# A change to a kernel

A Trainium2 kernel in raw Bass. Each change is traced through the code before it is run; then its result is given, and at the end why.

## The inputs

The reference program's inputs, by name, type and shape:

~~~text
x: float32 [8, 512, 256]
cond_1024: float32 [8, 256]
mask_BxS_bk1: bool [8, 512]
L0_cond_Wq: float32 [256, 256]
L0_cond_bq: float32 [256]
L0_cond_Wk: float32 [256, 256]
L0_cond_bk: float32 [256]
L0_cond_Wv: float32 [256, 256]
L0_cond_bv: float32 [256]
L0_cond_Wo: float32 [256, 256]
L0_cond_bo: float32 [256]
L0_cond_Wln1: float32 [256, 512]
L0_cond_bln1: float32 [512]
L0_cond_Wln2: float32 [256, 512]
L0_cond_bln2: float32 [512]
L0_cond_W1: float32 [256, 1024]
L0_cond_b1: float32 [1024]
L0_cond_W2: float32 [1024, 256]
L0_cond_b2: float32 [256]
L1_cond_W_mod: float32 [256, 1536]
L1_cond_b_mod: float32 [1536]
L1_cond_W_qkv: float32 [256, 3072]
L1_cond_W_out: float32 [1024, 256]
L1_cond_b_out: float32 [256]
L1_cond_W1: float32 [256, 1024]
L1_cond_b1: float32 [1024]
L1_cond_W2: float32 [1024, 256]
L1_cond_b2: float32 [256]
L2_cond_qkv_w: float32 [768, 256]
L2_cond_qkv_b: float32 [768]
L2_cond_proj_w: float32 [256, 256]
L2_cond_proj_b: float32 [256]
L2_cond_fc1_w: float32 [1024, 256]
L2_cond_fc1_b: float32 [1024]
L2_cond_fc2_w: float32 [256, 1024]
L2_cond_fc2_b: float32 [256]
L2_cond_ada_w: float32 [1536, 256]
L2_cond_ada_b: float32 [1536]
L3_cond_norm1_w: float32 [256]
L3_cond_norm1_b: float32 [256]
L3_cond_norm2_w: float32 [256]
L3_cond_norm2_b: float32 [256]
L3_cond_adaln1_W: float32 [256, 768]
L3_cond_adaln1_b: float32 [768]
L3_cond_adaln2_W: float32 [256, 768]
L3_cond_adaln2_b: float32 [768]
L3_cond_in_proj_W: float32 [256, 1024]
L3_cond_conv_w: float32 [512, 1, 4]
L3_cond_conv_b: float32 [512]
L3_cond_x_proj_W: float32 [512, 80]
L3_cond_dt_proj_W: float32 [16, 512]
L3_cond_dt_proj_b: float32 [512]
L3_cond_A_log: float32 [512, 32]
L3_cond_Dp: float32 [512]
L3_cond_out_proj_W: float32 [512, 256]
L3_cond_w1: float32 [256, 384]
L3_cond_w2: float32 [256, 384]
L3_cond_w3: float32 [384, 256]
~~~

## The kernel

This version passes the check below. Parts that the changes do not touch are left out, as marked.

~~~python
import concourse.bass as bass
from concourse import mybir
import math
from contextlib import ExitStack
from dataclasses import dataclass
FP32 = mybir.dt.float32
FP32R = mybir.dt.float32r
BF16 = mybir.dt.bfloat16
U8 = mybir.dt.uint8
ALU = mybir.AluOpType
ACT = mybir.ActivationFunctionType
AX = mybir.AxisListType
P = 128
B, T, D = 8, 512, 256
TT = T // P
DC = D // P
# ... lines 17 to 24 left out
HD = 16
# ... lines 26 to 28 left out
DI = 2 * D
IC = DI // P
NS = 32
DTR = D // 16
NJ = 2
HB = P // NJ
DTL = NS
TAPS = 4
HID = (int(2 / 3 * 2 * D) + 63) // 64 * 64
HC = HID // P
# ... lines 39 to 50 left out
    def at(self, name, n):
        lacking = self.lacking.get(name, 0) if self.batch == B - 1 else 0
        return self.of[name], self.batch * self.each.get(name, 0) - lacking + n
# ... lines 54 to 59 left out
        self.end = [end for _, end, _ in regions]
# ... lines 61 to 103 left out
    def transpose(self, nc, pe, ident, c, to):
        if c == 0:
            pe.wait_ge(*self.S.at("xn", TT))
        for t in range(TT):
            last = nc.tensor.transpose(to[:, t * P:(t + 1) * P], self.xn[:, t, c * P:(c + 1) * P], ident[:, :])
        last.then_inc(self.S["hT_filled"], 1)
# ... lines 110 to 124 left out
        self.S, self.ident, self.half, self.eps = S, ident, half, eps
# ... lines 126 to 133 left out
    def stats(self, nc, dve, x, n):
        S = self.S
        for t in range(TT):
            nc.vector.bn_stats(self.st[:, n, t, :], x[:, t, :]).then_inc(S["stats"], 1)
        dve.wait_ge(*S.at("stats", TT * (n + 1)))
        for t in range(TT):
            nc.vector.bn_aggr(self.mv[:, n, t, :], self.st[:, n, t, :]).then_inc(S["aggr"], 1)
    def scaled(self, nc, dve, x, n):
        S = self.S
        dve.wait_ge(*S.at("rstd", n + 1))
        if n or S.batch:
            dve.wait_ge(*S.at("hT_filled", DC * n))
        for t in range(TT):
            nc.vector.tensor_scalar(self.xn[:, t, :], x[:, t, :], self.mv[:, n, t, 0:1], self.rs[:, n, t:t + 1],
                                    ALU.subtract, ALU.mult).then_inc(S["xn"], 1)
    def gpsimd(self, nc, pool, n):
        S = self.S
# ... lines 151 to 155 left out
    def tensor(self, nc, pe, n, banks):
        S = self.S
        pe.wait_ge(*S.at("xn", TT * (n + 1)))
        for c in range(DC):
            for t in range(TT):
                last = nc.tensor.transpose(banks[c][:, t * P:(t + 1) * P], self.xn[:, t, c * P:(c + 1) * P],
                                           self.ident[:, :])
            last.then_inc(S["hT_filled"], 1)
    def scalar(self, nc, act, n, banks, hT, cur, scale, shift):
        S = self.S
        for c in range(DC):
            act.wait_ge(*S.at("hT_filled", DC * n + c + 1))
            nc.scalar.activation(hT[:, c, :], banks[c], ACT.Identity, bias=cur[:, shift + c:shift + c + 1],
                                 scale=cur[:, scale + c:scale + c + 1]).then_inc(S["hT"], 1)
class NormAhead:
    def __init__(self, norm, consts, sb, hT, mod0, n_mod, scale, shift):
        self.norm, self.x, self.mod, self.hT = norm, consts["x"], consts["mod"], hT
        self.mod0, self.n_mod, self.scale, self.shift = mod0, n_mod, scale, shift
        self.cur = sb("cur_ahead", [P, n_mod], FP32)
# ... lines 175 to 179 left out
    def scaled(self, nc, dve, b, n):
        self.norm.scaled(nc, dve, self.of(b), n)
# ... lines 182 to 184 left out
    def stats(self, nc, dve, b, n):
        self.take_columns(nc, dve, b)
        self.norm.stats(nc, dve, self.of(b), n)
    def scalar(self, nc, act, n, banks):
        act.wait_ge(self.norm.S["cur_ahead"], 1)
        self.norm.scalar(nc, act, n, banks, self.hT, self.cur, self.scale, self.shift)
# ... lines 191 to 207 left out
        self.S, self.mod, self.columns = S, mod, columns
# ... lines 209 to 235 left out
        nc.vector.tensor_tensor(x, x, tmp[:, k, :, :], ALU.add).then_inc(S["res"], 1)
    dve.wait_ge(*S.at("res", 2 * steps * (n + 1)))
AHEAD_AT = 5
def mlp_tensor(nc, pe, S, banks, hT, w1, w2, g, norm, ahead=None):
# ... lines 240 to 270 left out
        self.mod, self.ident, self.ones = consts["mod"], consts["ident"], consts["ones"]
# ... lines 272 to 371 left out
def narrow_attention_layer(nc, consts, io, tag, mod0, eps, masked, pool_of, regions):
    ident, ones, mod = consts["ident"], consts["ones"], consts["mod"]
    x = consts["x"]
    gated = masked
# ... lines 376 to 378 left out
        scale1, shift1, gate1, scale2, shift2, gate2 = DC, 0, 2 * DC, 4 * DC, 3 * DC, 5 * DC
    else:
        scale1, shift1, gate1, scale2, shift2, gate2 = 0, DC, None, 2 * DC, 3 * DC, None
# ... lines 382 to 391 left out
    QK_BANKS, V_BANKS, UP_BANKS = (7, 6, 0, 1), (2, 3), (4, 5, 2, 3)
    RES_STEPS = 3 if gated else 2
# ... lines 394 to 397 left out
    if True:
# ... lines 399 to 406 left out
        cur = sb("cur", [P, n_mod], FP32)
# ... lines 408 to 424 left out
        psum = consts["psum"]
        bank = [psum[:, n, :] for n in range(8)]
# ... lines 427 to 430 left out
        S = Semaphores(pool_of, LN_SEMS + [
            "load", "ones", "ones_in", "late", "cur", "gate_out", "gate_rows", "qk_filled", "v_filled", "qk", "part1", "rest", "part2",
            "part3", "v", "parts_out0", "parts_out1", "parts_out2", "parts_out3", "stacks0", "stacks1", "valid_in",
            "mask_in", "max_filled", "max_taken", "max_high", "max_low", "max_turned", "max_rows", "st_filled",
            "exp", "av", "oT", "turned", "rec", "normed", "oT_norm", "y_filled", "res", "up_filled", "gelu",
            "down_filled", "mlp_out", "mlp_res"], {
# ... lines 437 to 446 left out
        norm = Norm(sb, S, ident, consts["half"], eps)
        hT, hT_mlp = sb("hT", [P, DC, T], FP32), sb("hT_mlp", [P, DC, T], FP32)
# ... lines 449 to 505 left out
        def take_qk(dve, m, banks=QK_BANKS):
# ... lines 507 to 523 left out
        def take_v(dve, k, banks=V_BANKS):
# ... lines 525 to 536 left out
        def project_qk(pe, m, banks=QK_BANKS):
# ... lines 538 to 542 left out
        def project_v(pe, k, banks=V_BANKS):
# ... lines 544 to 797 left out
                    nc.vector.tensor_copy(cur[:, :], mod[:, b, mod0:mod0 + n_mod]).then_inc(S["cur"], 1)
# ... lines 799 to 1019 left out
        def body(following):
            F_of = lambda b: following if b == B - 1 else None
            with nc.Block() as block:
# ... lines 1023 to 1043 left out
                def _(pe):
# ... lines 1045 to 1050 left out
def wide_attention_layer(nc, consts, io, tag, mod0, eps, pool_of, regions):
    ident, ones, mod, x = consts["ident"], consts["ones"], consts["mod"], consts["x"]
    shift1, scale1, gate1, shift2, scale2, gate2 = (k * DC for k in range(6))
    n_mod = 6 * DC
    PAIRS = H // 2
    UNITS = PAIRS * TT
# ... lines 1057 to 1066 left out
    RES_STEPS = 3
    if True:
# ... lines 1069 to 1075 left out
        cur = sb("cur", [P, n_mod], FP32)
# ... lines 1077 to 1084 left out
        psum = consts["psum"]
        bank = [psum[:, n, :] for n in range(8)]
        S = Semaphores(pool_of, LN_SEMS + [
            "load", "late", "cur", "gate_out", "gate_rows", "proj_filled", "proj", "st_filled", "neg_max", "exp", "rec",
            "normed", "tr_filled0", "tr_filled1", "probs_T0", "probs_T1", "av", "oT", "y_filled", "res", "up_filled",
            "gelu", "down_filled"], {
            "cur_ahead": 1, "stats": 2 * TT, "aggr": 2 * TT, "var_eps": 2, "rstd": 2, "xn": 2 * TT, "hT_filled": 2 * DC,
            "hT": 2 * DC, "cur": 1, "gate_rows": 16, "proj_filled": PROJ, "proj": PROJ,
# ... lines 1093 to 1095 left out
        norm = Norm(sb, S, ident, consts["half"], eps)
        hT, hT_mlp = sb("hT", [P, DC, T], FP32), sb("hT_mlp", [P, DC, T], FP32)
# ... lines 1098 to 1101 left out
        UP_BANKS = (2, 3, 4, 5)
# ... lines 1103 to 1187 left out
        first = First(
            S=S, load=load, sync=nothing, rstd=lambda pool: norm.gpsimd(nc, pool, 0),
            stats=lambda dve: ahead.stats(nc, dve, 0, 0), scaled=lambda dve: ahead.scaled(nc, dve, 0, 0),
# ... lines 1191 to 1278 left out
        def scalar_batch(act, b, F):
# ... lines 1280 to 1289 left out
            for u in range(UNITS):
# ... lines 1291 to 1303 left out
                if u in AHEAD_AT_UNIT and more:
# ... lines 1305 to 1307 left out
                    nc.scalar.activation(hT[:, c, :], bank[PROJ_BANK], ACT.Identity,
                                         bias=ahead.cur[:, shift1 + c:shift1 + c + 1],
                                         scale=ahead.cur[:, scale1 + c:scale1 + c + 1]).then_inc(S["hT"], 1)
# ... lines 1311 to 1482 left out
        def body(following):
            F_of = lambda b: following if b == B - 1 else None
            with nc.Block() as block:
                @block.sync
                def _(sp):
# ... lines 1488 to 1491 left out
                def _(pool):
# ... lines 1493 to 1496 left out
                def _(dve):
# ... lines 1498 to 1501 left out
                def _(act):
# ... lines 1503 to 1506 left out
                def _(pe):
# ... lines 1508 to 1513 left out
def mamba_layer(nc, consts, io, tag, mod0, eps, store, store_half, pool_of, regions):
    ident, ones, mod, x = consts["ident"], consts["ones"], consts["mod"], consts["x"]
    shift1, scale1, gate1, shift2, scale2, gate2 = (k * DC for k in range(6))
    n_mod = 6 * DC
    PAD = TAPS - 1
    GROUPS = NS // NJ
    UNITS = 2 * GROUPS * IC
    OPS = TT * NJ
    DECAYS, HS, HCS, CS = 3, 3, 4, 4
    PAIRS_AHEAD = 6
# ... lines 1524 to 1530 stand in the diff
    DECAYED = DECAYS - 1
    STATS_AFTER, BIAS_AFTER, COLUMNS_AFTER, SCALED_AFTER = UNITS // 2, UNITS // 2 + 4, UNITS - 4, UNITS - 4
    CUR_AFTER = UNITS // 4
    SKEW = 2
    ROWS = DTL + 2 * NS
    dt_rows = (slice(0, DTL), slice(2 * NS, 2 * NS + DTL))
    c_rows = (slice(DTL, DTL + NS), slice(0, NS))
    b_rows = (slice(DTL + NS, DTL + 2 * NS), slice(NS, 2 * NS))
    x_cols = (slice(0, ROWS), slice(DTL, DTL + ROWS))
    half = lambda k: slice(HB * k, HB * (k + 1))
    def split(i):
        w, g, c = i // (GROUPS * IC), i // IC % GROUPS, i % IC
        return w, g, c
    if True:
        sb = Arena(nc, tag, regions)
        win = sb("win", [P, DC, 2 * DI], FP32)
        xpw = sb("xproj", [P, IC, DTL + ROWS], FP32)
        dtw = sb("dtw", [ROWS, DI], FP32)
        wout = sb("wout", [P, IC, D], FP32)
        w1, w2 = sb("w1", [P, DC, HID], FP32), sb("w2", [P, DC, HID], FP32)
        w3 = sb("w3", [P, HC, D], FP32)
        cw = sb("conv_w", [P, IC, TAPS], FP32)
        cb, dtb, dp = (sb(n, [P, IC], FP32) for n in ("conv_b", "dtb", "dp"))
        a_neg = sb("a_neg", [P, GROUPS, IC, 2], FP32)
        gather = sb("gather", [P, HB], FP32)
        cur = sb("cur", [P, n_mod], FP32)
        sz = sb("silu_z", [P, IC, T], FP32)
        y = sb("y", [P, IC, T], FP32)
        dtx_T = sb("dtx_T", [P, 2, TT, DI], FP32)
        b_T = sb("b_T", [P, 2, TT, NS], FP32)
        dt_rep = sb("dt_rep", [P, 2, IC, 2, T], FP32)
        mid_st, mid_mv = sb("mid_stats", [P, TT, 6], FP32), sb("mid_mean_var", [P, TT, 2], FP32)
        mid_ve, mid_rs, mid_bias = (sb(n, [P, TT], FP32) for n in ("mid_var_eps", "mid_rstd", "mid_bias"))
# ... lines 1564 to 1580 stand in the diff
        psum = consts["psum"]
# ... lines 1582 to 1590 stand in the diff
        norm = Norm(sb, S, ident, consts["half"], eps)
        hT = sb("hT", [P, DC, T], FP32)
        ahead = NormAhead(norm, consts, sb, hT, mod0, n_mod, scale1, shift1)
        dc = sb("dt_and_c", [ROWS, 2, T], FP32)
        gates = Gates(nc, tag, sb, S, mod, [mod0 + gate1, mod0 + gate2])
        hT_mlp = sb("hT_mlp", [P, DC, T], FP32)
        tmp = sb("res_tmp", [P, 2, 2, D], FP32)
        hid = sb("hid", [P, HC, T], FP32)
        xp = sb("x_padded", [P, IC, T + 2 * PAD], FP32)
        xs = sb("xs", [P, IC, 2, T], FP32)
        dt_all = sb("dt", [P, IC, 2, T], FP32)
        dtx_B = sb("dtx_B", [P, 2, TT, IC * 2, NJ, HB], FP32)
        decay = sb("decay", [P, DECAYS, 2, T], FP32)
        c_rep = sb("c_rep", [P, CS, T], FP32)
        h_buf = sb("h", [P, HS * 2 * T + SKEW], FP32)
        h = h_buf[:, SKEW:].rearrange("p (r s t) -> p r s t", r=HS, s=2)
        hc = sb("hc", [P, HCS, 2, T], FP32)
        mlp_tmp = hc[:, HCS - 1, :, :].rearrange("p s (t n) -> p s t n", n=D)
# ... lines 1609 to 1611 left out
        def load(sp):
# ... lines 1613 to 1617 left out
            sp.dma_start(xpw[:, :, c_rows[0]], xpv[:, :, DTR + NS:DTR + 2 * NS]).then_inc(S["load"], 16)
            sp.dma_start(xpw[:, :, b_rows[0]], xpv[:, :, DTR:DTR + NS]).then_inc(S["load"], 16)
            for w, col in ((0, 0), (1, ROWS)):
# ... lines 1621 to 1623 left out
        def late_sync(sp):
            for to, of in ((wout, "wout"), (w1, "w1"), (w2, "w2"), (w3, "w3")):
                sp.dma_start(to[:, :, :], io[tag + of].rearrange("(c p) n -> p c n", p=P)).then_inc(S["late"], 16)
        def gather_columns(dve):
            for k in range(2):
                nc.vector.tensor_copy(gather[half(k), :], ident[half(k), half(k)]).then_inc(S["gather"], 1)
        def negative_a(act):
            act.wait_ge(*S.at("load_a", 48))
            nc.scalar.activation(a_neg[:, :, :, :], a_neg[:, :, :, :], ACT.Exp).then_inc(S["a_neg"], 1)
            act.wait_ge(*S.at("a_neg", 1))
            nc.scalar.activation(a_neg[:, :, :, :], a_neg[:, :, :, :], ACT.Copy, scale=-1.0).then_inc(S["a_neg"], 1)
            act.wait_ge(*S.at("a_neg", 2))
# ... lines 1636 to 1641 stand in the diff
                                     dtx_T[:, w, t, :].rearrange("p (b d) -> p b d", d=HB), ACT.Copy,
                                     scale=b_T[:, w, t, NJ * g + j:NJ * g + j + 1]).then_inc(S["dtxB"], 1)
        def scale_last(k, ops):
            w, g, _ = split(k * IC)
            t = TT - 1
            for j in ops:
                nc.gpsimd.tensor_scalar(dtx_B[:, (k + 1) % 2, t, :, j, :],
# ... lines 1649 to 1654 stand in the diff
                nc.scalar.activation(decay[:, i % DECAYS, s, 1:T], dt_rep[:, w, c, s, 1:T], ACT.Exp,
                                     scale=a_neg[:, g, c, s:s + 1]).then_inc(S["decay"], 1)
        def c_of(i):
            return c_rep[:, i // IC % CS, :].unsqueeze(1).broadcast_to([P, 2, T])
        def fill_bx(i):
            k, c = i // IC, i % IC
            for s in range(2):
                for t in range(TT):
                    last = nc.tensor.transpose(
                        bx_psum(i)[:, s, t * P:(t + 1) * P],
# ... lines 1665 to 1672 stand in the diff
                for s in range(2):
                    for j in range(NJ):
                        sp.dma_start(dt_rep[half(j), :, c, s, :], dt_all[half(s), c, :, :]).then_inc(s_dt_rep[c], 16)
            sp.wait_ge(*S.at("c_out", 32))
# ... lines 1677 to 1683 left out
        def tail_gpsimd(pool):
            for k in range(2):
                pool.wait_ge(*S.at("aggr", 2 * (k + 1)))
                nc.gpsimd.tensor_scalar(norm.ve[:, 0, rows(k)], norm.mv[:, 0, rows(k), 1], eps, None, ALU.add)\
# ... lines 1688 to 1691 left out
        def tail_vector(dve, x_end):
            dve.wait_ge(*S.at("gate_rows", 16))
            for k in range(2):
                dve.wait_ge(*S.at("y_filled", k + 1))
                nc.vector.tensor_tensor(tmp[:, k, :, :], bank[4 + k].rearrange("p (t n) -> p t n", t=2),
                                        gates.rows[:, 0, :].unsqueeze(1).broadcast_to([P, 2, D]),
                                        ALU.mult).then_inc(S["res"], 1)
                dve.wait_ge(*S.at("res", RES_STEPS * k + 1))
                nc.vector.tensor_tensor(x_end[:, rows(k), :], x_end[:, rows(k), :], tmp[:, k, :, :],
                                        ALU.add).then_inc(S["res"], 1)
                dve.wait_ge(*S.at("res", RES_STEPS * (k + 1)))
                for t in (2 * k, 2 * k + 1):
                    nc.vector.bn_stats(norm.st[:, 0, t, :], x_end[:, t, :]).then_inc(S["stats"], 1)
                dve.wait_ge(*S.at("stats", 2 * (k + 1)))
# ... lines 1706 to 1718 left out
        def tail_scalar(act):
# ... lines 1720 to 1722 left out
            def take_rows(k):
                for c in range(DC):
                    act.wait_ge(*S.at("hT_filled", DC * k + c + 1))
                    nc.scalar.activation(hT_mlp[:, c, cols(k)], bank[c][:, cols(k)], ACT.Identity,
                                         bias=cur[:, shift2 + c:shift2 + c + 1],
                                         scale=cur[:, scale2 + c:scale2 + c + 1]).then_inc(S["hT"], 1)
# ... lines 1729 to 1739 left out
        def tail_tensor(pe):
            def transpose_rows(k):
                pe.wait_ge(*S.at("xn", 2 * (k + 1)))
                for c in range(DC):
# ... lines 1744 to 1746 left out
                    last.then_inc(S["hT_filled"], 1)
            def up_half(k, j):
                if j == 0:
                    pe.wait_ge(*S.at("hT", DC * (k + 1)))
                if k:
                    pe.wait_ge(*S.at("prod", j + 1))
                elif j == 2:
                    pe.wait_ge(*S.at("res", RES_STEPS + 1))
# ... lines 1755 to 1758 left out
                last.then_inc(S["up_filled"], 1)
# ... lines 1760 to 1764 left out
            for j in range(HC):
                up_half(1, j)
            for k in range(2):
                pe.wait_ge(*S.at("prod", HC * (k + 1)))
                for t in (2 * k, 2 * k + 1):
                    for j in range(HC):
                        last = nc.tensor.matmul(bank[k][:, (t % 2) * D:(t % 2 + 1) * D],
                                                hid[:, j, t * P:(t + 1) * P], w3[:, j, :],
                                                start=(j == 0), stop=(j == HC - 1))
                last.then_inc(S["down_filled"], 1)
        def between_gpsimd(pool, end, begin):
            if not begin:
                tail_gpsimd(pool)
                return
# ... lines 1779 to 1797 stand in the diff
                            dve.wait_ge(*S.at("tap0", 2 * c + w + 1))
                        else:
                            dve.wait_ge(*S.at("taps", 2 * ((TAPS - 1) * c + j - 2) + w + 1))
                        src = xp[:, c, j:j + T] if w == 0 else xp[:, c, T + 2 * PAD - 1 - j:2 * PAD - 1 - j:-1]
                        nc.vector.scalar_tensor_tensor(xs[:, c, w, :], src, cw[:, c, j:j + 1], xs[:, c, w, :],
# ... lines 1803 to 1849 stand in the diff
                    nc.scalar.activation(xs[:, c, w, :], src, ACT.Identity, bias=cb[:, c:c + 1],
                                         scale=cw[:, c, 0:1]).then_inc(S["tap0"], 1)
        def between_scalar(act, end, begin, nxt):
# ... lines 1853 to 1862 stand in the diff
            def silu_z(c):
                act.wait_ge(*S.at("in_filled", IC + c + 1))
                nc.scalar.activation(sz[:, c, :], bank[IN_BANKS[c]], ACT.Silu).then_inc(S["in_taken"], 1)
            def silu_x(c):
# ... lines 1867 to 1939 stand in the diff
            last.then_inc(S["in_filled"], 1)
        def between_tensor(pe, end, begin):
            if end:
                pe.wait_ge(*S.at("gated", IC))
                for t in range(TT):
# ... lines 1945 to 1948 left out
                    if t % 2:
                        last.then_inc(S["y_filled"], 1)
# ... lines 1951 to 1953 left out
            def project_x(c):
                pe.wait_ge(*S.at("xs", 2 * (c + 1)))
                for w in range(2):
                    last = nc.tensor.matmul(bank[DC_BANKS[w]][0:ROWS, :], xpw[:, c, x_cols[w]], xs[:, c, w, :],
                                            start=(c == 0), stop=(c == IC - 1))
                    if c == IC - 1:
                        last.then_inc(S["dc_filled"], 1)
            def project_dt(c):
# ... lines 1962 to 1971 stand in the diff
                    last = nc.tensor.matmul(dt_banks(c)[:, w, :], dtw[dt_rows[w], c * P:(c + 1) * P],
                                            dc[dt_rows[w], w, :], start=True, stop=True)
# ... lines 1974 to 2049 stand in the diff
            sp.dma_start(dp[:, :], io[tag + "dp"]).then_inc(S["load_a"], 16)
            sp.dma_start(a_neg[:, :, :, :].rearrange("p g c s -> p (g c s)"), io[tag + "alog"]).then_inc(S["load_a"], 16)
            between_sync(sp)
        def first_tensor_project(pe):
            pe.wait_ge(*S.at("load", 16 * LOADS))
            pe.wait_ge(*S.at("hT", DC))
            for m in range(IC):
                project_in(pe, m, FIRST_BANKS)
# ... lines 2058 to 2060 left out
        def first_scalar_end(act):
            act.wait_ge(*S.at("load_a", 48))
            between_scalar(act, False, True, 0)
        first = First(
            S=S, load=load, sync=first_sync, rstd=lambda pool: norm.gpsimd(nc, pool, 0),
            stats=lambda dve: ahead.stats(nc, dve, 0, 0), scaled=lambda dve: ahead.scaled(nc, dve, 0, 0),
            xn=norm.xn, hT=hT, cur=ahead.cur, scale=scale1, shift=shift1,
# ... lines 2068 to 2073 left out
        def sync_batch(sp, b):
            begin, x_of_b = about(b)
            if S.batch:
                sp.wait_ge(*S.at("dtxT_filled", 0))
            for k in range(UNITS // IC):
                if k == STORE_AT and b:
                    sp.wait_ge(*S.at("mlp_add", 0))
# ... lines 2081 to 2083 left out
                w, g, _ = split(k * IC)
# ... lines 2085 to 2121 left out
                    nc.gpsimd.tensor_tensor(x_half, x_half, mlp_tmp[:, k, :, :], ALU.add).then_inc(S["mlp_add"], 1)
# ... lines 2123 to 2142 left out
                    nc.gpsimd.tensor_copy(cur[:, :], mod[:, b, mod0:mod0 + n_mod]).then_inc(S["cur"], 1)
# ... lines 2144 to 2147 left out
        def vector_batch(dve, b):
# ... lines 2149 to 2161 left out
            def gate(c):
                dve.wait_ge(*S.at("y_sum", UNITS - IC + c + 1))
                nc.vector.tensor_tensor(sz[:, c, :], y_psum[:, c, :], sz[:, c, :], ALU.mult).then_inc(S["gated"], 1)
# ... lines 2165 to 2187 left out
        def scalar_batch(act, b):
# ... lines 2189 to 2204 left out
            for i in range(UNITS):
# ... lines 2206 to 2209 left out
                if i == SCALED_AFTER and begin:
                    act.wait_ge(*S.at("norm_bias", 2))
                    act.wait_ge(*S.at("bx_filled", UNITS - IC - FILLED))
                    for t in range(TT):
                        nc.scalar.activation(norm.xn[:, t, :], x[:, b + 1, t, :], ACT.Identity,
                                             bias=mid_bias[:, t:t + 1], scale=mid_rs[:, t:t + 1]).then_inc(S["xn"], 1)
            between_scalar(act, True, begin, b + 1)
        def tensor_batch(pe, b):
            begin, x_of_b = about(b)
            def fill(i):
                k, c = i // IC, i % IC
                if c == 0 and k:
                    pe.wait_ge(*S.at("dtxB", scaled(k)))
                    pe.wait_ge(*S.at("dtxB_pool", pool_scaled(k)))
                if i >= 2:
                    pe.wait_ge(*S.at("scan", i - 1))
                fill_bx(i)
            def y_sum(i):
                w, g, c = split(i)
                if i in (IC - 2, IC - 1) and S.batch:
                    pe.wait_ge(*S.at("res", i - (IC - 1)))
                if i == UNITS - 1:
                    pe.wait_ge(*S.at("hc_last", 1))
                else:
                    pe.wait_ge(*S.at("hc", i + 1))
                for s in range(2):
                    row = hc[:, i % HCS, s, :] if w == 0 else hc[:, i % HCS, s, ::-1]
                    last = nc.tensor.matmul(y_psum[half(s), c, :], gather[:, :], row,
                                            start=(w == 0 and g == 0), stop=(w == 1 and g == GROUPS - 1))
                last.then_inc(S["y_sum"], 1)
            def y_add(c):
                if S.batch:
                    pe.wait_ge(*S.at("y_init", c + 1 - IC))
                nc.tensor.matmul(y_psum[:, c, :], ident[:, :], y[:, c, :], start=False, stop=False)                    .then_inc(S["y_added"], 1)
            for i in range(UNITS):
                if FILLED <= i + 1 < UNITS:
# ... lines 2246 to 2264 stand in the diff
                pe.wait_ge(*S.at("late", 16 * 4))
            between_tensor(pe, True, begin)
        def body():
            with nc.Block() as block:
                @block.sync
                def _(sp):
# ... lines 2271 to 2274 left out
                def _(pool):
# ... lines 2276 to 2279 left out
                def _(dve):
# ... lines 2281 to 2284 left out
                def _(act):
# ... lines 2286 to 2289 left out
                def _(pe):
# ... lines 2291 to 2382 left out
def program(nc, io, out):
    for name, dt, rows in (("valid", FP32, B), ("valid16", BF16, B), ("bar16", BF16, B), ("ones16", BF16, 1)):
        io[name] = nc.dram_tensor(f"{name}_dram", (rows, T), dt, kind="Internal").ap()
    with ExitStack() as ctx:
# ... lines 2387 to 2392 left out
        consts["psum"] = ctx.enter_context(nc.psum_tensor("psum", [P, 8, T], FP32))
# ... lines 2394 to 2409 left out
        with nc.Block() as block:
            @block.sync
            def _(sp):
# ... lines 2413 to 2428 left out
~~~

## The check

Each version is built for the chip and then run in the instruction-level simulator with its race detector on. The run must end, and the outputs must be finite and agree with the reference within bounds. A version can fail by a data race, a semaphore race, a deadlock, NaN or inf, wrong values, a read of memory that it has not written, or a refusal by the build. The simulator fills memory that was never written with NaN and refuses most reads of bytes that still belong to an earlier tile.

## Change 1, to the kernel above

~~~diff
--- before.py
+++ after.py
@@ -1524,7 +1524,9 @@
     RES_STEPS = 2
     ADDED_AT = tuple(range(4 * IC, 8 * IC, IC))
     pool_ops = lambda k: 1 + k % 2
-    scaled = lambda groups: sum(OPS - pool_ops(k % GROUPS) for k in range(1, groups + 1))
+    VEC_OPS = 4
+    scaled = lambda groups: sum(OPS - pool_ops(k % GROUPS) for k in range(1, groups + 1)) \
+        - (VEC_OPS if groups == UNITS // IC else 0)
     pool_scaled = lambda groups: sum(pool_ops(k % GROUPS) for k in range(1, groups + 1))
     RESIDUAL_AFTER, STORE_AT, ROWS_FIRST_AT = (1, 2), 3, 10
     FILLED = 2
@@ -1564,17 +1566,17 @@
         S = Semaphores(pool_of, LN_SEMS + [
             "zeroed", "load", "load_a", "a_neg", "gather", "late", "cur", "gate_out", "gate_rows", "pads", "in_filled", "in_taken", "tap0", "taps", "xs",
             "dc_filled", "dc", "bT_filled", "bT", "c_out", "dt_filled", "dt", "y_first", "y_init", "dtx",
-            "dtxT_filled", "dtxT", "zero", "c_rep", "dtxB", "dtxB_pool", "decay", "bx_filled", "scan",
-            "hc", "hc_last", "norm_bias", "mlp_add", "y_sum", "y_added", "gated", "y_filled", "res", "up_filled", "silu", "prod",
+            "dtxT_filled", "dtxT_fwd", "dtxT_back", "zero", "c_rep", "dtxB", "dtxB_pool", "dtxB_vec", "decay", "bx_filled", "scan",
+            "hc", "hc_last", "norm_bias", "mlp_add", "y_sum", "y_added", "gated", "y_filled", "res", "up_filled", "tanh", "silu", "prod",
             "down_filled"], {
             "cur_ahead": 1, "stats": 2 * TT, "aggr": 2 * TT, "var_eps": 2, "rstd": 2, "xn": 2 * TT, "hT_filled": 2 * DC,
             "hT": 2 * DC, "cur": 1, "gate_rows": 16, "pads": 2, "in_filled": 2 * IC,
             "in_taken": 2 * IC, "tap0": 2 * IC, "taps": 2 * (TAPS - 1) * IC, "xs": 2 * IC, "dc_filled": 2, "dc": 2,
             "bT_filled": 1, "bT": 1, "c_out": 32, "dt_filled": IC, "dt": IC, "y_first": IC, "y_init": IC, "dtx": IC,
-            "dtxT_filled": 2 * IC, "dtxT": 2 * IC, "zero": 1, "c_rep": 16 * NJ * UNITS // IC,
+            "dtxT_filled": 2 * IC, "dtxT_fwd": IC, "dtxT_back": IC, "dtxB_vec": VEC_OPS, "zero": 1, "c_rep": 16 * NJ * UNITS // IC,
             "dtxB": scaled(UNITS // IC), "dtxB_pool": pool_scaled(UNITS // IC), "decay": 2 * UNITS, "bx_filled": UNITS,
             "scan": UNITS, "hc": UNITS - 1, "hc_last": 1, "norm_bias": 2, "y_sum": UNITS, "y_added": IC, "gated": IC, "y_filled": 2,
-            "res": 2 * RES_STEPS + 2, "mlp_add": 2, "up_filled": HC, "silu": HC, "prod": HC, "down_filled": 2})
+            "res": 2 * RES_STEPS + 2, "mlp_add": 2, "up_filled": HC, "tanh": HC, "silu": HC, "prod": HC, "down_filled": 2})
         s_dt_rep = [nc.alloc_semaphore(f"{tag}_dt_rep{c}") for c in range(IC)]
         PER_CHUNK = 16 * 2 * NJ
         dt_rep_of = lambda b: PER_CHUNK * (b + 1)
@@ -1582,9 +1584,10 @@
         bank = [psum[:, n, :] for n in range(8)]
         bx_psum = lambda i: psum[:, 2 * (i % 2):2 * (i % 2) + 2, :]
         y_psum = psum[:, 4:8, :]
-        IN_BANKS = (2, 3, 0, 1)
+        IN_BANKS = (0, 1, 2, 3)
         DC_BANKS = (6, 7)
-        dt_banks = lambda c: psum[:, (2, 0, 4, 2)[c]:(2, 0, 4, 2)[c] + 2, :]
+        dt_banks = lambda c: psum[:, (0, 4, 2, 0)[c]:(0, 4, 2, 0)[c] + 2, :]
+        dtxT_bank = lambda c, w: bank[(4, 2)[c % 2] + w]
         UP_BANKS = ((6, 7), (4, 5), (2, 3))
         bT_psum = psum[:, 6:8, 0:TT * NS]
         c_dram = nc.dram_tensor(f"{tag}_c_dram", (2, NS, T), FP32, kind="Internal").ap()
@@ -1636,6 +1639,8 @@
         def scale_pair(q):
             k, c = q // IC, q % IC
             w, g, _ = split(k * IC)
+            if k == 0 and c < VEC_OPS // NJ:
+                return
             for op in (2 * c, 2 * c + 1)[0:NJ - pool_ops(k) if c == IC - 1 else NJ]:
                 t, j = op // NJ, op % NJ
                 nc.scalar.activation(dtx_B[:, (k + 1) % 2, t, :, j, :],
@@ -1649,6 +1654,13 @@
                                         dtx_T[:, w, t, :].rearrange("p (b d) -> p b d", d=HB),
                                         b_T[:, w, t, NJ * g + j:NJ * g + j + 1], 1.0,
                                         ALU.mult, ALU.mult).then_inc(S["dtxB_pool"], 1)
+        def scale_first(dve):
+            w, g, _ = split(0)
+            for op in range(VEC_OPS):
+                t, j = op // NJ, op % NJ
+                nc.vector.tensor_scalar(dtx_B[:, 1, t, :, j, :], dtx_T[:, w, t, :].rearrange("p (b d) -> p b d", d=HB),
+                                        b_T[:, w, t, NJ * g + j:NJ * g + j + 1], None,
+                                        ALU.mult).then_inc(S["dtxB_vec"], 1)
         def decay_unit(i):
             w, g, c = split(i)
             for s in range(2):
@@ -1665,8 +1677,8 @@
                         dtx_B[:, (k + 1) % 2, t, 2 * c + s, :, :].rearrange("p j d -> p (j d)"), ident[:, :])
             last.then_inc(S["bx_filled"], 1)
         def between_sync(sp):
+            sp.wait_ge(*S.at("dc", 2))
             for w in range(2):
-                sp.wait_ge(*S.at("dc", w + 1))
                 sp.dma_start(c_dram[w], dc[c_rows[w], w, :]).then_inc(S["c_out"], 16)
             for c in range(IC):
                 sp.wait_ge(*S.at("dt", c + 1))
@@ -1779,19 +1791,32 @@
             if begin and end:
                 pool.wait_ge(*S.at("scan", UNITS))
                 pads(pool)
+            if begin:
+                skip_terms(pool, end)
             if end:
                 norm.gpsimd(nc, pool, 1 if begin else 0)
             if begin:
                 pool.wait_ge(*S.at("taps", 2 * (TAPS - 1) * IC))
                 nc.gpsimd.memset(decay[:, :, :, 0:1], 0.0).then_inc(S["zero"], 1)
                 pool.wait_ge(*S.at("bT", 1))
-                pool.wait_ge(*S.at("dtxT", 2 * IC))
+                pool.wait_ge(*S.at("dtxT_fwd", IC))
                 pool.wait_ge(*S.at("hT", (2 if end else 1) * DC))
                 pool.wait_ge(*S.at("c_out", 32))
                 scale_last(0, range(NJ - pool_ops(0), NJ))
-        def convolve(dve):
+        def skip_terms(pool, end):
+            if end:
+                pool.wait_ge(*S.at("y_added", IC))
+            else:
+                pool.wait_ge(*S.at("load_a", 48))
+            for c in range(IC):
+                pool.wait_ge(*S.at("xs", 2 * (c + 1)))
+                nc.gpsimd.tensor_tensor(y[:, c, :], xs[:, c, 0, :], xs[:, c, 1, ::-1], ALU.add).then_inc(S["y_first"], 1)
+                pool.wait_ge(*S.at("y_first", c + 1))
+                nc.gpsimd.tensor_scalar(y[:, c, :], y[:, c, :], dp[:, c:c + 1], 1.0, ALU.mult, ALU.mult)\
+                    .then_inc(S["y_init"], 1)
+        def convolve(dve, chunks=range(IC)):
             dve.wait_ge(*S.at("pads", 2))
-            for c in range(IC):
+            for c in chunks:
                 for j in range(1, TAPS):
                     for w in range(2):
                         if j == 1:
@@ -1803,47 +1828,70 @@
                                                        ALU.mult, ALU.add).then_inc(S["taps"], 1)
         def between_vector(dve, x_end, nxt, gate):
             end, begin = x_end is not None, nxt < B
-            if end:
+            if begin and end:
+                gate(0)
+                gate(1)
+                convolve(dve, range(1))
+                gate(2)
+                gate(3)
+                convolve(dve, range(1, IC))
+            elif end:
                 for c in range(IC):
                     gate(c)
-            if begin and end:
-                convolve(dve)
             if not begin:
                 tail_vector(dve, x_end)
                 return
-            def y_init(c):
-                dve.wait_ge(*S.at("y_first", c + 1))
-                dve.wait_ge(*S.at("xs", 2 * (c + 1)))
-                nc.vector.scalar_tensor_tensor(y[:, c, :], xs[:, c, 1, ::-1], dp[:, c:c + 1], y[:, c, :],
-                                               ALU.mult, ALU.add).then_inc(S["y_init"], 1)
+            def dtx(c):
+                dve.wait_ge(*S.at("dt", c + 1))
+                dve.wait_ge(*S.at("y_init", c + 1))
+                nc.vector.tensor_tensor(xs[:, c, :, :], dt_all[:, c, :, :], xs[:, c, :, :], ALU.mult).then_inc(S["dtx"], 1)
+            def take_back(c):
+                dve.wait_ge(*S.at("dtxT_filled", 2 * c + 2))
+                nc.vector.tensor_copy(dtx_T[:, 1, :, c * P:(c + 1) * P],
+                                      dtxT_bank(c, 1).rearrange("p (t d) -> p t d", t=TT)).then_inc(S["dtxT_back"], 1)
             if end:
                 dve.wait_ge(*S.at("gate_rows", 16))
                 residual(nc, dve, S, [psum[:, 4, :], psum[:, 5, :]], None, gates.rows[:, 0, :], tmp, x_end, 0,
                          "y_filled")
-                norm.stats(nc, dve, x_end, 1 if begin else 0)
-            if begin:
-                for c in range(IC // 2):
-                    y_init(c)
+                norm.stats(nc, dve, x_end, 1)
+                norm.scaled(nc, dve, x_end, 1)
+            dve.wait_ge(*S.at("dc_filled", 2))
+            nc.vector.tensor_copy(dc[:, 1, :], bank[DC_BANKS[1]][0:ROWS, :]).then_inc(S["dc"], 1)
+            dtx(0)
+            dve.wait_ge(*S.at("bT_filled", 1))
+            nc.vector.tensor_copy(b_T[:, :, :, :].rearrange("p w t n -> p w (t n)"), bT_psum).then_inc(S["bT"], 1)
+            dtx(1)
             if end:
-                norm.scaled(nc, dve, x_end, 1 if begin else 0)
-            if begin:
-                for c in range(IC // 2, IC):
-                    y_init(c)
-                for c in range(IC):
-                    dve.wait_ge(*S.at("dt", c + 1))
-                    dve.wait_ge(*S.at("y_init", c + 1))
-                    nc.vector.tensor_tensor(xs[:, c, :, :], dt_all[:, c, :, :], xs[:, c, :, :],
-                                            ALU.mult).then_inc(S["dtx"], 1)
+                dve.wait_ge(*S.at("cur", 1))
+                for c in range(DC):
+                    dve.wait_ge(*S.at("hT_filled", DC + c + 1))
+                    nc.vector.tensor_scalar(hT_mlp[:, c, :], bank[6 + c], cur[:, scale2 + c:scale2 + c + 1],
+                                            cur[:, shift2 + c:shift2 + c + 1], ALU.mult, ALU.add).then_inc(S["hT"], 1)
+            take_back(0)
+            dtx(2)
+            take_back(1)
+            dtx(3)
+            take_back(2)
+            take_back(3)
+            dve.wait_ge(*S.at("c_out", 32))
+            dve.wait_ge(*S.at("dtxT_fwd", IC))
+            scale_first(dve)
             if end:
                 for j in range(HC):
+                    dve.wait_ge(*S.at("tanh", j + 1))
+                    nc.vector.scalar_tensor_tensor(hid[:, j, :], hid[:, j, :], 1.0, bank[UP_BANKS[j][0]],
+                                                   ALU.add, ALU.mult).then_inc(S["silu"], 1)
                     dve.wait_ge(*S.at("silu", j + 1))
-                    nc.vector.tensor_tensor(hid[:, j, :], hid[:, j, :], bank[UP_BANKS[j][1]],
-                                            ALU.mult).then_inc(S["prod"], 1)
-        def take_x(act, banks):
+                    nc.vector.scalar_tensor_tensor(hid[:, j, :], hid[:, j, :], 0.5, bank[UP_BANKS[j][1]],
+                                                   ALU.mult, ALU.mult).then_inc(S["prod"], 1)
+        def take_x(act, banks, scanned=False):
             act.wait_ge(*S.at("pads", 2))
             for c in range(IC):
                 act.wait_ge(*S.at("in_filled", c + 1))
                 nc.scalar.activation(xp[:, c, PAD:PAD + T], bank[banks[c]], ACT.Copy).then_inc(S["in_taken"], 1)
+                if scanned and c == 0:
+                    act.wait_ge(*S.at("hc", UNITS - 1))
+                    act.wait_ge(*S.at("hc_last", 1))
                 act.wait_ge(*S.at("in_taken", c + 1))
                 for w in range(2):
                     src = xp[:, c, 0:T] if w == 0 else xp[:, c, T + 2 * PAD - 1:2 * PAD - 1:-1]
@@ -1853,10 +1901,7 @@
             if begin and end:
                 act.wait_ge(*S.at("cur_ahead", 1))
                 ahead.scalar(nc, act, 0, bank[0:DC])
-                act.wait_ge(*S.at("cur", 1))
-                act.wait_ge(*S.at("hc", UNITS - 1))
-                act.wait_ge(*S.at("hc_last", 1))
-                take_x(act, IN_BANKS)
+                take_x(act, IN_BANKS, scanned=True)
             elif end:
                 tail_scalar(act)
                 return
@@ -1867,73 +1912,49 @@
                 for w in range(2):
                     act.wait_ge(*S.at("taps", 2 * ((TAPS - 1) * c + TAPS - 2) + w + 1))
                     nc.scalar.activation(xs[:, c, w, :], xs[:, c, w, :], ACT.Silu).then_inc(S["xs"], 1)
-            def y_first(c):
-                act.wait_ge(*S.at("xs", 2 * (c + 1)))
-                if end:
-                    act.wait_ge(*S.at("gated", c + 1))
-                nc.scalar.activation(y[:, c, :], xs[:, c, 0, :], ACT.Copy,
-                                     scale=dp[:, c:c + 1]).then_inc(S["y_first"], 1)
             def softplus(c):
                 act.wait_ge(*S.at("dt_filled", c + 1))
                 nc.scalar.activation(dt_all[:, c, :, :], dt_banks(c), ACT.Softplus, bias=dtb[:, c:c + 1])\
                     .then_inc(S["dt"], 1)
-            def take_dtx_T(c):
-                for w in range(2):
-                    act.wait_ge(*S.at("dtxT_filled", 2 * c + w + 1))
-                    nc.scalar.activation(dtx_T[:, w, :, c * P:(c + 1) * P],
-                                         bank[w].rearrange("p (t d) -> p t d", t=TT),
-                                         ACT.Copy).then_inc(S["dtxT"], 1)
-            def silu_up(j):
+            def take_forward(c):
+                act.wait_ge(*S.at("dtxT_filled", 2 * c + 1))
+                nc.scalar.activation(dtx_T[:, 0, :, c * P:(c + 1) * P],
+                                     dtxT_bank(c, 0).rearrange("p (t d) -> p t d", t=TT),
+                                     ACT.Copy).then_inc(S["dtxT_fwd"], 1)
+            def tanh_up(j):
                 act.wait_ge(*S.at("up_filled", j + 1))
-                nc.scalar.activation(hid[:, j, :], bank[UP_BANKS[j][0]], ACT.Silu).then_inc(S["silu"], 1)
-            if begin:
-                silu_x(0)
-                silu_z(0)
-                silu_z(1)
-                silu_x(1)
-                silu_x(2)
-                for c in range(IC - 1):
-                    y_first(c)
-                silu_x(3)
-                for w in range(2):
-                    act.wait_ge(*S.at("dc_filled", w + 1))
-                    nc.scalar.activation(dc[:, w, :], bank[DC_BANKS[w]][0:ROWS, :], ACT.Copy).then_inc(S["dc"], 1)
-                y_first(3)
-                silu_z(2)
-                silu_z(3)
-                softplus(0)
-                act.wait_ge(*S.at("bT_filled", 1))
-                nc.scalar.activation(b_T[:, :, :, :].rearrange("p w t n -> p w (t n)"), bT_psum,
-                                     ACT.Copy).then_inc(S["bT"], 1)
-                softplus(1)
+                nc.scalar.activation(hid[:, j, :], bank[UP_BANKS[j][0]], ACT.Tanh, scale=0.5).then_inc(S["tanh"], 1)
+            silu_x(0)
+            silu_x(1)
+            silu_x(2)
+            silu_z(0)
+            silu_z(1)
+            silu_x(3)
+            silu_z(2)
+            silu_z(3)
+            act.wait_ge(*S.at("dc_filled", 1))
+            nc.scalar.activation(dc[:, 0, :], bank[DC_BANKS[0]][0:ROWS, :], ACT.Copy).then_inc(S["dc"], 1)
+            for c in range(IC):
+                softplus(c)
+            for c in range(IC):
+                take_forward(c)
+            act.wait_ge(*S.at("c_out", 32))
+            act.wait_ge(*S.at("bT", 1))
+            for q in range(IC):
+                scale_pair(q)
             if end:
-                norm.scalar(nc, act, 1 if begin else 0, bank[6:8], hT_mlp, cur, scale2, shift2)
-            if begin:
-                softplus(2)
-                softplus(3)
-            if begin:
-                take_dtx_T(0)
+                for j in range(HC - 1):
+                    tanh_up(j)
+            else:
+                negative_a(act)
+            for i in range(DECAYED):
+                act.wait_ge(s_dt_rep[split(i)[2]], dt_rep_of(nxt))
+                decay_unit(i)
             if end:
-                silu_up(0)
-            if begin:
-                for c in range(1, IC):
-                    take_dtx_T(c)
-                act.wait_ge(*S.at("c_out", 32))
-                act.wait_ge(*S.at("dtxT", 2 * IC))
-                for q in range(IC):
-                    scale_pair(q)
-            if end:
-                for j in range(1, HC):
-                    silu_up(j)
-            if begin:
-                if not end:
-                    negative_a(act)
-                for i in range(DECAYED):
-                    act.wait_ge(s_dt_rep[split(i)[2]], dt_rep_of(nxt))
-                    decay_unit(i)
+                tanh_up(HC - 1)
         def project_in(pe, m, banks=IN_BANKS):
             if m >= IC:
-                pe.wait_ge(*S.at("in_taken", m - IC + 1))
+                pe.wait_ge(*S.at("in_taken", IC))
             for c in range(DC):
                 last = nc.tensor.matmul(bank[banks[m % IC]], win[:, c, m * P:(m + 1) * P], hT[:, c, :],
                                         start=(c == 0), stop=(c == DC - 1))
@@ -1962,10 +1983,10 @@
                 if c == 0:
                     pe.wait_ge(*S.at("dc", 2))
                     pe.wait_ge(*S.at("in_taken", 2 * IC - 2))
-                if c == 1:
+                if c == 1 and end:
+                    pe.wait_ge(*S.at("res", 2 * 2))
+                if c == 2:
                     pe.wait_ge(*S.at("in_taken", 2 * IC))
-                if c == 2 and end:
-                    pe.wait_ge(*S.at("res", 2 * 2))
                 if c == 3:
                     pe.wait_ge(*S.at("dt", 1))
                 for w in range(2):
@@ -1974,76 +1995,70 @@
                 last.then_inc(S["dt_filled"], 1)
             def fill_dtx_T(c):
                 pe.wait_ge(*S.at("dtx", c + 1))
-                if c == 0:
-                    pe.wait_ge(*S.at("dt", 2))
+                if c < 2:
+                    pe.wait_ge(*S.at("dt", c + 2))
+                else:
+                    pe.wait_ge(*S.at("dtxT_fwd", c - 1))
+                    pe.wait_ge(*S.at("dtxT_back", c - 1))
                 for w in range(2):
-                    if c:
-                        pe.wait_ge(*S.at("dtxT", 2 * (c - 1) + w + 1))
                     for t in range(TT):
-                        last = nc.tensor.transpose(bank[w][:, t * P:(t + 1) * P], xs[:, c, w, t * P:(t + 1) * P],
+                        last = nc.tensor.transpose(dtxT_bank(c, w)[:, t * P:(t + 1) * P], xs[:, c, w, t * P:(t + 1) * P],
                                                    ident[:, :])
                     last.then_inc(S["dtxT_filled"], 1)
             def first_fill(i):
-                pe.wait_ge(*S.at("dtxB", scaled(UNITS // IC) if end else OPS - pool_ops(0)))
+                pe.wait_ge(*S.at("dtxB", scaled(UNITS // IC) if end else OPS - pool_ops(0) - VEC_OPS))
                 pe.wait_ge(*S.at("dtxB_pool", pool_scaled(UNITS // IC) if end else pool_ops(0)))
-                pe.wait_ge(*S.at("dtxT", 2 * IC))
+                pe.wait_ge(*S.at("dtxB_vec", VEC_OPS))
+                pe.wait_ge(*S.at("dt", IC))
                 fill_bx(i)
             def project_up(j):
-                if j == 1 and begin:
-                    pe.wait_ge(*S.at("dt", 3))
-                if j == 2 and begin:
-                    pe.wait_ge(*S.at("dt", 4))
+                if j:
+                    pe.wait_ge(*S.at("dtxT_fwd", 2 + j))
+                    pe.wait_ge(*S.at("dtxT_back", 2 + j))
                 for to, w in zip(UP_BANKS[j], (w1, w2)):
                     for c in range(DC):
                         last = nc.tensor.matmul(bank[to], w[:, c, j * P:(j + 1) * P], hT_mlp[:, c, :],
                                                 start=(c == 0), stop=(c == DC - 1))
                 last.then_inc(S["up_filled"], 1)
-            if begin:
-                project_in(pe, IC)
-                project_in(pe, IC + 1)
-                for c in range(IC):
-                    project_x(c)
-                project_in(pe, IC + 2)
-                project_in(pe, IC + 3)
-                project_dt(0)
-                for w in range(2):
-                    for t in range(TT):
-                        last = nc.tensor.transpose(bT_psum[:, w, t * NS:(t + 1) * NS], dc[b_rows[w], w, t * P:(t + 1) * P],
-                                                   ident[b_rows[w], b_rows[w]])
-                last.then_inc(S["bT_filled"], 1)
-                for c in range(1, IC):
-                    project_dt(c)
+            for c in range(IC):
+                project_in(pe, IC + c)
+            for c in range(IC):
+                project_x(c)
+            project_dt(0)
+            project_dt(1)
+            for w in range(2):
+                for t in range(TT):
+                    last = nc.tensor.transpose(bT_psum[:, w, t * NS:(t + 1) * NS], dc[b_rows[w], w, t * P:(t + 1) * P],
+                                               ident[b_rows[w], b_rows[w]])
+            last.then_inc(S["bT_filled"], 1)
+            project_dt(2)
+            project_dt(3)
             if end:
-                if begin:
-                    pe.wait_ge(*S.at("bT", 1))
-                norm.tensor(nc, pe, 1 if begin else 0, bank[6:8])
-            if begin:
-                fill_dtx_T(0)
+                pe.wait_ge(*S.at("bT", 1))
+                norm.tensor(nc, pe, 1, bank[6:8])
+            fill_dtx_T(0)
+            fill_dtx_T(1)
             if end:
-                pe.wait_ge(*S.at("hT", (2 if begin else 1) * DC))
+                pe.wait_ge(*S.at("hT", 2 * DC))
                 project_up(0)
-            if begin:
-                for c in range(1, IC):
-                    fill_dtx_T(c)
-            if end:
-                for j in range(1, HC):
-                    project_up(j)
-                if begin:
-                    first_fill(0)
-                pe.wait_ge(*S.at("prod", HC))
-                if begin:
-                    first_fill(1)
-                for t in range(TT):
-                    for j in range(HC):
-                        last = nc.tensor.matmul(bank[6 + t // 2][:, (t % 2) * D:(t % 2 + 1) * D],
-                                                hid[:, j, t * P:(t + 1) * P], w3[:, j, :],
-                                                start=(j == 0), stop=(j == HC - 1))
-                    if t % 2:
-                        last.then_inc(S["down_filled"], 1)
-            if begin and not end:
-                pe.wait_ge(*S.at("dt", IC))
+            fill_dtx_T(2)
+            fill_dtx_T(3)
+            if not end:
                 for i in range(FILLED):
                     first_fill(i)
+                return
+            project_up(1)
+            project_up(2)
+            first_fill(0)
+            pe.wait_ge(*S.at("prod", HC))
+            first_fill(1)
+            for t in range(TT):
+                for j in range(HC):
+                    last = nc.tensor.matmul(bank[6 + t // 2][:, (t % 2) * D:(t % 2 + 1) * D],
+                                            hid[:, j, t * P:(t + 1) * P], w3[:, j, :],
+                                            start=(j == 0), stop=(j == HC - 1))
+                if t % 2:
+                    last.then_inc(S["down_filled"], 1)
         FIRST_BANKS = (7, 6, 0, 1)
         def first_sync(sp):
             sp.dma_start(dtb[:, :], io[tag + "dtb"]).then_inc(S["load_a"], 16)
@@ -2246,19 +2261,20 @@
                     fill(i + 1)
                 if i in ADDED_AT:
                     y_add(ADDED_AT.index(i))
+                if i == UNITS - 1 and begin:
+                    pe.wait_ge(*S.at("scan", UNITS - 1))
+                    norm.tensor(nc, pe, 0, bank[0:DC])
                 if i >= 2:
                     y_sum(i - 2)
             if begin:
-                pe.wait_ge(*S.at("scan", UNITS - 1))
-                norm.tensor(nc, pe, 0, bank[0:DC])
+                pe.wait_ge(*S.at("hT", DC))
+                project_in(pe, 0)
             y_sum(UNITS - 2)
             if begin:
-                pe.wait_ge(*S.at("scan", UNITS))
-                pe.wait_ge(*S.at("hT", DC))
-                project_in(pe, 0)
+                project_in(pe, 1)
             y_sum(UNITS - 1)
             if begin:
-                project_in(pe, 1)
+                pe.wait_ge(*S.at("scan", UNITS))
                 project_in(pe, 2)
                 project_in(pe, 3)
             if b == 0:
~~~

### Trace

1. Hunks in order.
- `scaled` drops by `VEC_OPS = 4` for 32 groups.
- Semaphores: `dtxT` splits into `dtxT_fwd` and `dtxT_back`; `dtxB_vec` and `tanh` are new.
- PSUM: `IN_BANKS` becomes (0,1,2,3), `dt_banks` starts at 0,4,2,0, and `dtxT_bank` gives 4/5 or 2/3.
- `scale_pair` skips c = 0,1 of group 0, and `scale_first` does those four ops on the Vector engine.
- `between_sync` waits `dc` 2 once.
- `skip_terms` moves `y` to the Pool engine; `convolve` takes chunks.
- `between_vector` interleaves gates with taps, and gains the `dc[:,1]`, `b_T`, `hT_mlp`, backward `dtx_T` and SiLU-product work.
- `take_x` moves the `hc` waits behind the first `xp` copy.
- `between_scalar` is reordered: `take_forward`, `tanh_up`, fewer waits.
- The TensorE between-phase and batch end are reordered with new waits.

2. Counts. UNITS = 2·16·4 = 128, so there are 32 groups, and OPS = 8. Does group 0 add up? `pool_ops(0)` = 1, so Pool does 1. ScalarE does ops 4,5 at c=2 and op 6 at c=3, which is 3. The Vector engine does 0..3, which is 4. The total is 8. The first pass waits for `OPS - pool_ops(0) - VEC_OPS` = 3, which agrees. The per-batch total uses `scaled(32)`, reduced by 4, while `fill` uses `scaled(k)` with k ≤ 31, before the wrapped group 0. These are consistent.

3. Batch end on TensorE. At i=127 it waits `scan` 127 and transposes into banks 0,1. Unit 126 used banks 0,1 and is scanned; unit 127 holds banks 2,3. `project_in(0)` waits `hT` DC, after both transposed banks were read. `project_in(2)` and `(3)` wait `scan` 128 before taking banks 2,3. Those banks are clean.

4. Can the gates and the first convolution lock? `gate(0)` and `gate(1)` need sums of units 124 and 125, issued before the `hT` wait. `convolve(range(1))` needs `tap0`, hence projection 0, `pads`, `hc` and `hc_last`. None needs `gate(2)`. `gate(2)` then needs `y_sum(126)`, which follows projection 0 on TensorE and no vector tap. No cycle appears.

5. `take_x` now writes `xp` chunk 0 before the `hc` waits. Could `xp` share bytes with `h`, `c_rep` or `hc`? The arena layout is left out, so this stays undecided. The `pads` wait still follows `scan` 128, and the `xs` write follows the `hc` waits.

6. Bank walk.
- z projections wait `in_taken` 4 and fill banks 0..3.
- dt(0) takes 0,1 after `in_taken` 6, meaning z0 and z1 are consumed.
- dt(1) takes 4,5 after `res` 4 where a residual exists.
- dt(2) takes 2,3 after `in_taken` 8.
- dt(3) takes 0,1 after `dt` 1.
- Transposed dtx(0) uses 4,5 after `dt` 2, and dtx(1) uses 2,3 after `dt` 3.
- dtx(2) waits fwd 1 and back 1; dtx(3) waits 2 and 2.
- Up(1) on 4,5 waits 3 and 3; up(2) on 2,3 waits 4 and 4.
- `first_fill(0)` on 0,1 waits `dt` 4. In the first pass `first_fill(1)` on 2,3 has `dtxB_vec` 4, which comes after `take_back(3)`.

7. `dc` has two incrementers, but its printed consumers wait for the sum 2. ScalarE reads bank 6 while TensorE may write bank 7, which is a different bank. `b_T` is copied after `bT_filled`, and its transposes follow `dc` 2 on TensorE. The previous batch's DMA read of `dc` is covered by the vector wait on `c_out` 32.

8. Pool: `y` is overwritten after `y_added` 4. Its second op waits `y_first` c+1, and `dtx(c)` waits `y_init` c+1 before changing `xs`. The backward `xs` view keeps legal dimensions and Pool touches only SBUF. Pool's `norm.gpsimd` now follows `xs` 8; that requires convolution, issued before residual and stats, so it does not close a loop.

9. SiLU by tanh: hid = tanh(u/2), then (hid+1)·u, then 0.5·hid·v, which equals silu(u)·v. The dependent vector op waits `silu` j+1. The values agree. Each vector instruction has one PSUM tensor input, so the PSUM operand limit is kept.

10. Now `dtx_T` forward. Writer: `nc.scalar.activation(dtx_T[:, 0, :, c * P:(c + 1) * P], ...)` with `.then_inc(S["dtxT_fwd"], 1)`, c = 0..3. Reader on the same engine: `scale_pair(q)`, input `dtx_T[:, w, t, :].rearrange("p (b d) -> p b d", d=HB)`, all 512 columns. q=0 and q=1 return; q=2 runs op 4, t=2, j=0, w=0. It reads columns 384..511, just written by `take_forward(3)`.

11. Which wait separates them? The printed lines are `act.wait_ge(*S.at("c_out", 32))` and `act.wait_ge(*S.at("bT", 1))`. The removed line was `act.wait_ge(*S.at("dtxT", 2 * IC))`. `c_out` is raised by DMAs of `dc`, and `bT` by the vector copy of `b_T`. Neither follows `take_forward(3)`.

12. Could another path imply completion? TensorE waits for fwd 1 and 2 in `fill_dtx_T`, and for 3 and 4 in `project_up`; the Vector engine waits fwd 4 before `scale_first`, and Pool waits fwd 4 before `scale_last`. None of these signals returns to ScalarE before `scale_pair(2)`. In the first pass `project_up` does not even run.

13. Does ScalarE's FIFO close it? FIFO gives issue order. The Trainium skill's VectorE: DVE Perf Modes page says same-engine read-after-write is unsafe without a semaphore, with stale reads measured, a ScalarE accumulator output feeding a following `scale` among them. Within this file, `negative_a` waits `a_neg` on its own engine, and `take_x` waits `in_taken` c+1 before reading back `xp`. This pair lacks that wait: an unordered write and read of `dtx_T[:, 0, :, 384:512]`.

14. Remaining places. The other new same-engine dependence, `scale_first` reading `b_T`, is written by the same Vector engine. No explicit `bT` self-wait stands there, but `dtxT_fwd` 4 follows TensorE work. With `end`, TensorE waits `bT` 1 before `norm.tensor`, hence before dtx transposes, so the path returns through `dtxT_filled`. In the first pass that wait is absent; however fill 0 needs `dtx` 1 only and fill 1 needs `dtx` 2. No printed signal for `b_T` completion need return to the Vector engine there, though several later vector ops lie between. That is a second, weaker instance of the same fault.

15. Weighing: no deadlock, bank conflict or arithmetic fault emerged. The `xp` overlap is undecided. The missing ScalarE self-wait lies on every schedule, already in the first pass, and is met before any output comparison. The forecast is a data race on `dtx_T` between `take_forward(3)` and `scale_pair(2)`.

Verdict before the run: it fails with a data race (chance of passing: 6 in 100).

### Result

The version failed with a data race.

~~~text
RaceCondition: Single-core race (core 0)
READ(l3__dtx_T_167) without proper synchronization with prior op WRITE(l3__dtx_T_167) which is Activation instruction #2079, but this READ is only synchronized with Activation instructions through #2078.
Prior Instruction I-23139 : ACT Activation wait:S[body1_33]>=5 out=[dt.float32@l3__dtx_T_167_set+256:[[4096, 128], [512, 4], [1, 128]]] in=[dt.float32@psum_set+2048:[[4096, 128], [1, 512]], 0, 1, 0] func=ActivationFunctionType.Copy  update:S[body1_34]++1
Current Instruction I-23144 : ACT Activation wait:S[body1_26]>=1 out=[dt.float32@l3__dtx_B_190_set+6144:[[8192, 128], [128, 8], [1, 64]]] in=[dt.float32@l3__dtx_T_167_set+1024:[[4096, 128], [1, 512]], 0, dt.float32@l3__b_T_168_set+64:[[256, 128], [1, 1]], 0] func=ActivationFunctionType.Copy  update:S[body1_38]++1
~~~

## Trying a fix

Steps 10 to 13 found it. Prior I-23139, offset 256 and wait 5, is `take_forward(2)`; current I-23144, offset 1024, is op 4 of `scale_pair(2)`. #2078 is `take_forward(1)`. ScalarE needs `dtxT_fwd` 4; step 14's `scale_first` gets its `bT` wait too.

~~~diff
--- before.py
+++ after.py
@@ -1876,4 +1876,5 @@
             dve.wait_ge(*S.at("c_out", 32))
             dve.wait_ge(*S.at("dtxT_fwd", IC))
+            dve.wait_ge(*S.at("bT", 1))
             scale_first(dve)
             if end:
@@ -1941,4 +1942,5 @@
             act.wait_ge(*S.at("c_out", 32))
             act.wait_ge(*S.at("bT", 1))
+            act.wait_ge(*S.at("dtxT_fwd", IC))
             for q in range(IC):
                 scale_pair(q)
~~~

`dtxT_fwd` reaches IC only when all four forward copies have completed, so every column that `scale_pair` reads is ordered. `bT` 1 does the same for `b_T`. Both waits name increments issued earlier on the waiting engine, so no deadlock or new count arises. What remains is a fault hidden behind the first: the undecided `xp` overlap of step 5, or a left-out reader that the reordering exposes. That risk is moderate. Chance of passing: 80 in 100.

The patched version passed the check.

The pass confirms that `dtxT_fwd` IC before `scale_pair` cures the race; the patched version was not run on a chip. It keeps the whole change and gives up only the freedom to start op 4 before the last forward copies complete. The `bT` wait before `scale_first` is added order: `dtx(1)`, `fill_dtx_T(1)` and `take_back(1)` already order the `b_T` copy. No run tested that hunk alone.

## Why change 1 failed

With no explicit drain between the two, a read of what the same engine wrote needs a wait on the write's completion, or a signal chain that returns to that engine; issue order alone does not give it. The rule comes from the check's message, and the Trainium skill's page VectorE: DVE Perf Modes agrees. Before the change, `act.wait_ge(*S.at("dtxT", 2 * IC))` supplied it. No run here shows harm on a chip: the page's measured cases are Vector operations and a ScalarE accumulator output, not this plain ScalarE copy, and waits on other counters stand between the copies and the read.

The trace in hindsight. The forecast was right. Steps 10, 11 and 13 decided it. Step 12 is false in "None of these signals returns to ScalarE": fwd 1 and 2 return through `fill_dtx_T(2)` and `fill_dtx_T(3)`, whose `dtxT_filled` `take_forward` awaits. Step 15 names `take_forward(3)`, while the reported writer is `take_forward(2)`; columns 256..383 were open as well. Step 14 is false in "No printed signal for `b_T` completion need return": the copy precedes `dtx(1)` in the vector queue, `fill_dtx_T(1)` waits `dtx` 2, and `take_back(1)` waits its result. So its "second, weaker instance of the same fault" is no fault. Step 5 rested on the left-out arena layout; the patched version's pass settles that doubt for the check only.

To carry over. When a counter is split between engines and a wait on it is removed, check every reader on the producing engine itself: follow each last write to a signal that comes back to that engine before the read.
